# A change to a kernel

A Trainium2 kernel in raw Bass. Each change is traced through the code before it is run; then its result is given, and at the end why.

## The inputs

From the reference program:

~~~python
kernel_name = 'mk_gnn_resnorm_d4_gnn_r8_17ee26'
~~~

The reference program's inputs, by name, type and shape:

~~~text
x: float32 [6250, 64]
src: int32 [200000]
dst: int32 [200000]
edge_attr_32: float32 [200000, 32]
edge_attr_4: float32 [200000, 4]
edge_type_33: int32 [200000]
edge_type_64: int32 [200000]
L0_gnn_w1: float32 [32, 32]
L0_gnn_b1: float32 [32]
L0_gnn_w2: float32 [32, 1024]
L0_gnn_b2: float32 [1024]
L1_gnn_weight: float32 [8, 64, 64]
L1_gnn_w_comp: float32 [64, 8]
L1_gnn_loop_weight: float32 [64, 64]
L1_gnn_bias: float32 [64]
L2_gnn_weight: float32 [64, 64]
L2_gnn_bias: float32 [64]
L3_gnn_relation_emb: float32 [32, 64]
~~~

## The kernel

This version passes the check below. Parts that the changes do not touch are left out, as marked.

~~~python
from contextlib import ExitStack
import concourse.bass as bass
from concourse import mybir
ALU = mybir.AluOpType
ACT = mybir.ActivationFunctionType
F32 = mybir.dt.float32
I32 = mybir.dt.int32
U32 = mybir.dt.uint32
BF16 = mybir.dt.bfloat16
AX = mybir.AxisListType.X
P = 128
N, D, E = 6250, 64, 200000
# ... lines 13 to 15 left out
EP = 125
ET = E // EP
GS = 2 * P
BG = 8
BT = 2 * BG
NG = -(-(E + NC * (GS - 1)) // GS)
NB = -(-NG // BG)
NB += NB % 2
NG = NB * BG
NT = NG * 2
SLOTS = NG * GS
MUL, HID, SH, NBAS, NREL1 = 16, 32, 4, 8, 64
NREL3 = 32
RA = 48
R_SH, R_SRC, R_LANE, R_COEF = 32, 36, 37, 40
# ... lines 31 to 36 left out
CBITS = (NC - 1).bit_length()
PACK = 24 // CBITS
SEED = 2
class Chain:
    def __init__(self, eng, sem):
        self.eng, self.sem, self.n = eng, sem, 0
    def step(self, ins):
        self.n += 1
        ins.then_inc(self.sem, 1)
    def sync(self):
        self.eng.wait_ge(self.sem, self.n)
    def do(self, ins):
        self.step(ins)
        self.sync()
    def restart(self):
        self.eng.sem_clear(self.sem)
        self.n = 0
def hold(eng, turn, sem, val):
    eng.wait_ge(sem, val)
    eng.sem_inc(turn, 1)
def alloc(nc, ctx):
    def sb(name, shape, dt=F32):
        return ctx.enter_context(nc.sbuf_tensor(name, shape, dt))
    def ps(name, shape, dt=F32):
        return ctx.enter_context(nc.psum_tensor(name, shape, dt))
    def sem(name):
        return ctx.enter_context(nc.semaphore(name))
    return sb, ps, sem
def rank_phase(nc, g, x, src, dst, rec_a, rec_b):
    with ExitStack() as ctx:
        sb, ps, sem = alloc(nc, ctx)
# ... lines 68 to 73 left out
        acc = sb("acc", [EP, ET])
# ... lines 75 to 92 left out
        chain_s = sem("rank_chain")
# ... lines 94 to 99 left out
        block = ctx.enter_context(nc.Block())
        @block.gpsimd
        def _(pool):
            imprecise = dict(allow_small_or_imprecise_dtypes=True)
            pool.iota(g["row"][:, :], [[1, P]], base=0, channel_multiplier=0, **imprecise).then_inc(iota_done, 1)
            pool.iota(g["lane"][:, :], [[1, 1]], base=0, channel_multiplier=1, **imprecise).then_inc(iota_done, 1)
            pool.iota(gidx[:, :], [[1, NG]], base=0, channel_multiplier=0, **imprecise).then_inc(iota_done, 1)
            f = fill[:, :].rearrange("p (n r) -> p n r", r=RA)
            pool.memset(f[:, :, 0:R_LANE], 0.0).then_inc(fill_done, 1)
            pool.memset(f[:, :, R_LANE:R_LANE + 1], -1.0).then_inc(fill_done, 1)
            pool.memset(f[:, :, R_LANE + 1:RA], 0.0).then_inc(fill_done, 1)
            f = fill_b[:, :].rearrange("p (n r) -> p n r", r=RB)
            pool.memset(f[:, :, 0:1], -1.0).then_inc(fill_done, 1)
            pool.memset(f[:, :, 1:RB], 0.0).then_inc(fill_done, 1)
        @block.sync
        def _(sp):
# ... lines 116 to 123 left out
            ra = rec_a.rearrange("(p m n) r -> p m (n r)", p=P, n=13)
            rb = rec_b.rearrange("(p m n) r -> p m (n r)", p=P, n=13 * 8)
            m_a, m_b = per, per // 8
            with sp.Fori(0, m_a) as m:
                sp.dma_start(ra[:, bass.ds(m, 1), :], fill[:, :]).then_inc(filled, 16)
            with sp.Fori(0, m_b) as m:
                sp.dma_start(rb[:, bass.ds(m, 1), :], fill_b[:, :]).then_inc(filled, 16)
# ... lines 131 to 168 left out
                    ch.do(dve.tensor_scalar(mask[:, :], high[:, :], g["row"][0:EP, bass.ds(c, 1)], 0.0, ALU.is_equal, ALU.add,
                                            accum_out=count[:, bass.ds(c, 1)]))
# ... lines 171 to 193 left out
                ch.do(dve.scalar_tensor_tensor(out=g["map"][k][:, :], in0=four[:, :, 1], scalar=float(2 ** CBITS),
                                               in1=four[:, :, 0], op0=ALU.mult, op1=ALU.add))
                ch.restart()
                with dve.Fori(0, NC) as c:
                    ch.do(dve.tensor_scalar(mask[:, :], high[:, :], g["row"][0:EP, bass.ds(c, 1)], None, ALU.is_equal))
# ... lines 199 to 202 left out
def scatter_phase(nc, g, ea_t, ea4, type64, type33, w1, b1, w_comp, rec_a, rec_b):
    with ExitStack() as ctx:
        sb, ps, sem = alloc(nc, ctx)
        C = 16
        NBLK = ET // C
        W = C * EP
# ... lines 209 to 224 left out
        p_coef = [ps(f"p_coef{q}", [P, 512]) for q in range(2)]
# ... lines 226 to 231 left out
        chain_s = sem("s_chain")
        typed = sem("typed")
        hots = sem("hots")
# ... lines 235 to 237 left out
        turn = sem("s_turn")
        block = ctx.enter_context(nc.Block())
        @block.sync
        def _(sp):
# ... lines 242 to 245 left out
            with sp.Fori(0, NBLK // 2) as it:
                for q in range(2):
                    b = it * 2 + q
                    sp.wait_ge(edges_done, b + 1)
                    sp.dma_start(eat[q][0:HID, :], ea_t[:, bass.ds(b * W, W)]).then_inc(in_loaded[q], 16)
                    sp.dma_start(t64[q][:, :], type64[:, bass.ds(b * W, W)].broadcast_to([NREL1, W])).then_inc(in_loaded[q], 16)
                    sp.wait_ge(sent[q], it * (32 * C) + 16)
                    sp.dma_start(rec[q][:, :, R_SH:R_SH + SH], ea4[:, bass.ds(b * C, C), :]).then_inc(sh_loaded[q], 16)
# ... lines 254 to 271 left out
        def _(pe):
# ... lines 273 to 276 left out
            pe.sem_inc(edges_done, SEED)
            pe.sem_inc(deg_done, 1)
            with pe.Fori(0, NBLK // 2) as it:
                for q in range(2):
# ... lines 281 to 286 left out
                    for j in range(C):
                        ins = pe.matmul(p_coef[q][0:EP, j * NBAS:(j + 1) * NBAS], oht[q][:, j * EP:(j + 1) * EP], wcs[:, :],
                                        start=True, stop=True)
                    ins.then_inc(edges_done, 1)
                    hold(pe, turn, hots, b + 1)
                    for k in range(2):
                        for j in range(C):
                            ins = pe.matmul(p_deg[k][:, 0:NC], ohl[:, k, j, :], ohh[:, k, j, :], start=False,
                                            stop=False, skip_group_check=True)
                    ins.then_inc(deg_done, 1)
        @block.scalar
        def _(act):
            act.sem_inc(acted, 2 * SEED)
            with act.Fori(0, NBLK // 2) as it:
                for q in range(2):
                    b = it * 2 + q
                    hold(act, turn, edges_done, b + 1 + SEED)
                    hold(act, turn, sent[q], it * (32 * C) + 16)
                    act.activation(rec[q][:, :, 0:HID], p_hid[q][0:EP, :, :], ACT.Silu).then_inc(acted, 1)
                    act.activation(rec[q][:, :, R_COEF:RA], p_coef[q][0:EP, 0:C * NBAS].rearrange("p (c b) -> p c b", b=NBAS),
                                   ACT.Copy).then_inc(acted, 1)
        @block.vector
        def _(dve):
# ... lines 310 to 321 left out
            lane3 = g["row"][0:EP, :].unsqueeze(1).broadcast_to([EP, C, P])
            chunk3 = g["row"][0:EP, 0:NC].unsqueeze(1).broadcast_to([EP, C, NC])
            with dve.Fori(0, NBLK // 2) as it:
                for q in range(2):
# ... lines 326 to 347 left out
                    dve.sem_inc(hots, 1)
# ... lines 349 to 353 left out
def shared(g, names):
    for n in names:
        if n not in g["sems"]:
            g["sems"][n] = g["top"].enter_context(g["nc"].semaphore(n))
# ... lines 358 to 361 left out
        def _(sp):
            for s in sems:
                sp.sem_clear(s)
def bc(ap, shape):
    return ap.broadcast_to(shape)
def store_nodes(sp, table, src, width, done):
    full = (NC - 1) * P
    sp.dma_start(table[0:full, 0:width].rearrange("(c p) d -> p c d", p=P), src[:, 0:NC - 1, 0:width]).then_inc(done, 16)
    rest = min(table.shape[0] - full, P)
    sp.dma_start(table[full:full + rest, 0:width], src[0:rest, NC - 1, 0:width]).then_inc(done, 16)
def norm_phase(nc, g, upd, scale, table, tag, bias=None, relu=False):
    with ExitStack() as ctx:
        sb, ps, sem = alloc(nc, ctx)
        y = sb("y" + tag, [P, NC, D])
        stat = sb("stat" + tag, [P, 4, NC])
        stored = sem("stored" + tag) if table is not None else None
        both = shared(g, ("n_chain", "var_done", "root_done", "x_done"))
        chain_s, var_done, root_done, x_done = both
        ctx.callback(clear_shared, nc, both)
        block = ctx.enter_context(nc.Block())
# ... lines 382 to 404 left out
        def _(act):
            act.wait_ge(var_done, 1)
            act.activation(stat[:, 3, :], stat[:, 2, :], ACT.Sqrt).then_inc(root_done, 1)
        if table is not None:
            @block.sync
            def _(sp):
                sp.wait_ge(x_done, 1)
                store_nodes(sp, table, g["x"], D, stored)
                sp.wait_ge(stored, 32)
def times_phase(nc, g, src, weight, width, dst, tag, w=None):
    with ExitStack() as ctx:
        sb, ps, sem = alloc(nc, ctx)
        K = 7
# ... lines 418 to 423 left out
        both = shared(g, ("staged", "turn_done", "copied", "out_done", "kept", "t_turn"))
        staged, turn_done, copied, out_done, kept, turn = both
        ctx.callback(clear_shared, nc, both)
        block = ctx.enter_context(nc.Block())
        @block.sync
        def _(sp):
            if weight is not None:
                sp.dma_start(w[:, :], weight).then_inc(loaded, 16)
            else:
                sp.sem_inc(loaded, 16)
            sp.wait_ge(loaded, 16)
        @block.vector
        def _(dve):
            dve.sem_inc(kept, 1)
            with dve.Fori(0, NC // K) as i:
                hold(dve, turn, kept, i + 1)
                dve.tensor_copy(stage[:, :, :], src[:, bass.ds(i * K, K), 0:D]).then_inc(staged, 1)
                hold(dve, turn, out_done, i + 1)
                dve.tensor_copy(dst[:, bass.ds(i * K, K), 0:width],
                                p_out[:, 0:K * width].rearrange("p (k d) -> p k d", d=width)).then_inc(kept, 1)
        @block.tensor
        def _(pe):
            pe.wait_ge(loaded, 16)
            with pe.Fori(0, NC // K) as i:
                hold(pe, turn, staged, i + 1)
                for k in range(K):
                    ins = pe.transpose(p_turn[:, k, :], stage[:, k, :], g["ident"][:, :])
                ins.then_inc(turn_done, 1)
                hold(pe, turn, copied, i + 1)
                for k in range(K):
                    ins = pe.matmul(p_out[:, k * width:(k + 1) * width], turned[:, k, :], w[:, :], start=True, stop=True)
                ins.then_inc(out_done, 1)
        @block.scalar
        def _(act):
            with act.Fori(0, NC // K) as i:
                hold(act, turn, turn_done, i + 1)
                act.activation(turned[:, 0:K, :], p_turn[:, 0:K, :], ACT.Copy).then_inc(copied, 1)
def all_blocks(eng, blocks, body):
    with eng.Fori(0, blocks // 2 - 1) as it:
        for q in range(2):
            body(it * 2 + q, q, it, 2)
    for q in range(2):
        body(blocks - 2 + q, q, blocks // 2 - 1, 1 - q)
def chunks(eng, gmap, word):
    v = eng.value_load(gmap[0:1, bass.ds(word, 1)], min_val=0, max_val=2 ** (CBITS * PACK) - 1)
    regs = [eng.to_reg((v >> (CBITS * f)) & (2 ** CBITS - 1)) for f in range(PACK)]
    return [eng.bass.s_assert_within(eng.snap(r), 0, NC - 1,
                                     skip_runtime_bounds_check_because="the map's entries are made with a minimum with NC - 1")
            for r in regs]
def add_groups(dve, ch, chunk, acc, part):
    for k, c in enumerate(chunk):
        at = acc[:, bass.ds(c, 1), :]
        ch.do(dve.tensor_tensor(at, at, part(k), ALU.add))
def product_phase(nc, g, x, w2, b2, rec_a, acc):
    with ExitStack() as ctx:
        sb, ps, sem = alloc(nc, ctx)
# ... lines 480 to 488 left out
        idx = [sb(f"l0_idx{q}", [P, BT], U32) for q in range(2)]
        hot = [sb(f"l0_hot{q}", [P, BT, P]) for q in range(2)]
        xg = [sb(f"l0_xg{q}", [P, BT, D]) for q in range(2)]
# ... lines 492 to 499 left out
        p_sum = ps("l0_sum", [P, BG, D])
        loaded, rec_in = sem("l0_loaded"), [sem(f"rec_in{q}") for q in range(2)]
        gathered = [sem(f"l0_gathered{q}") for q in range(2)]
        turned, kept, rad_done, tile_done, msg_done, sum_done, rec_used, w_done, turn, chain_s, pc, feat_done, split_done, w_split, w_stacked, added = (
            sem("l0_" + n) for n in ("turned", "kept", "rad_done", "tile_done", "msg_done", "sum_done",
                                     "rec_used", "w_done", "turn", "chain", "pool_chain", "feat_done", "split_done", "w_split", "w_stacked", "added"))
        block = ctx.enter_context(nc.Block())
        ra = rec_a.rearrange("(n p k) r -> p n (k r)", p=P, k=2)
        @block.sync
        def _(sp):
# ... lines 510 to 515 left out
            with sp.Fori(0, NB // 2) as it:
                for q in range(2):
                    b = it * 2 + q
                    sp.wait_ge(rec_used, b + 1)
                    sp.dma_start(rec[q][:, :, :].rearrange("p (n k) r -> p n (k r)", k=2),
                                 ra[:, bass.ds(b * BG, BG), :]).then_inc(rec_in[q], 16)
        @block.gpsimd
        def _(pool):
# ... lines 524 to 529 left out
            with pool.Fori(0, NB // 2) as it:
                for q in range(2):
# ... lines 532 to 545 left out
                    ch.step(pool.tensor_copy(g["src_a"][:, bass.ds(b * BT, BT)], rec[q][:, :, R_SRC]))
                    ch.step(pool.tensor_copy(g["lane_a"][:, bass.ds(b * BT, BT)], rec[q][:, :, R_LANE]))
                    ch.sync()
                    for j in range(BT):
                        pool.indirect_dma_start(xg[q][:, j, :], None, x[:, :],
                                                bass.IndirectOffsetOnAxis(ap=idx[q][:, j:j + 1], axis=0)).then_inc(gathered[q], 16)
# ... lines 552 to 568 left out
        def _(act):
            act.sem_inc(kept, SEED)
            with act.Fori(0, NB) as b:
                for k in range(BT // 4):
                    hold(act, turn, turned, b * (BT // 4) + k + 1)
                    hold(act, turn, rad_done, b * BT + 4 * k + 1)
                    act.activation(hid_t[k % 2][:, :, :, :], p_turn[:, :, :, :], ACT.Copy).then_inc(kept, 1)
        @block.tensor
        def _(pe):
            pe.wait_ge(w_done, 1)
            pe.wait_ge(w_stacked, 6 * 16)
            pe.sem_inc(added, 1)
            pe.sem_inc(rad_done, 5)
            Q = BT // 4
            def turn_quad(b, q, k):
                hold(pe, turn, kept, b * Q + (k + SEED))
                for j in range(4):
                    for i in range(2):
                        ins = pe.transpose(p_turn[:, j, i, :], h_stack[q][:, 4 * k + j, i, :, :].rearrange("p a c -> p (a c)"),
                                           ident_b[:, :])
                ins.then_inc(turned, 1)
            def tile(b, j):
                hold(pe, turn, tile_done, b * BT + (j + 1))
                for i in range(2):
                    for h in range(2):
                        ins = pe.matmul(p_rad[j % 2][:, h * 512:(h + 1) * 512], hid_t[j // 4 % 2][:, j % 4, i, :],
                                        w_stack[i][:, h * 512:(h + 1) * 512], start=(i == 0), stop=(i == 1))
                ins.then_inc(rad_done, 1)
# ... lines 597 to 603 left out
            def body(b, q, it, left):
                for j in range(2, BT):
                    if j % 4 == 0:
                        hold(pe, turn, kept, b * Q + (j // 4 + 1 + SEED))
# ... lines 608 to 610 left out
                if left:
                    first_tiles(b + 1, 1 - q, it + q)
                hold(pe, turn, msg_done, b + 1)
                hold(pe, turn, added, b + 1)
                for j in range(BT):
                    ins = pe.matmul(p_sum[:, j // 2, :], hot[q][:, j, :], msg[:, j, :], start=(j % 2 == 0), stop=(j % 2 == 1))
                ins.then_inc(sum_done, 1)
            first_tiles(0, 0, 0)
            all_blocks(pe, NB, body)
        @block.vector
        def _(dve):
            ch = Chain(dve, chain_s)
            alpha = (2.0 * MUL) ** -0.5
            ch.step(dve.tensor_copy(ident_b[:, :], g["ident"][:, :]))
            ch.step(dve.memset(acc[:, :, :], 0.0))
            dve.wait_ge(loaded, 32)
            ch.step(dve.tensor_scalar(w2s[:, 0:MUL * MUL], w2s[:, 0:MUL * MUL], alpha, None, ALU.mult))
            ch.step(dve.tensor_scalar(w2s[:, MUL * MUL:COLS], w2s[:, MUL * MUL:COLS], alpha * 3.0 ** -0.5, None, ALU.mult))
# ... lines 629 to 634 left out
            ch.restart()
            dve.sem_inc(w_done, 1)
            lane3 = bc(g["row"][:, :].unsqueeze(1), [P, BT, P])
            dve.sem_inc(tile_done, SEED)
            dve.sem_inc(rec_used, SEED)
            def hots(q, trip):
                dve.wait_ge(rec_in[q], trip * 16 + 16)
                ch.step(dve.tensor_tensor(hot[q][:, :, :], lane3, bc(rec[q][:, :, R_LANE:R_LANE + 1], [P, BT, P]), ALU.is_equal))
            def products(b, q, j):
# ... lines 644 to 646 left out
                ch.step(dve.tensor_tensor(o[:, 0:48, :].rearrange("p (a w) u -> p a w u", a=3), w[:, 0:3],
                                          bc(f[:, j, 0:3, :].unsqueeze(2), [P, 3, MUL, MUL]), ALU.mult))
                ch.step(dve.tensor_tensor(o[:, 48:96, :].rearrange("p (w i) u -> p w i u", i=3),
                                          bc(w[:, 3].unsqueeze(2), [P, MUL, 3, MUL]),
                                          bc(f[:, j, 3:6, :].unsqueeze(1), [P, MUL, 3, MUL]), ALU.mult))
            def reduce(j, behind):
                dve.wait_ge(chain_s, ch.n - behind)
                ch.step(dve.tensor_reduce(red[:, j, :], prod[j % 3][:, :, :], AX, ALU.add))
            EARLY = BG + 2
            def first_tiles(b, q, add=lambda k: None):
# ... lines 657 to 659 left out
                dve.wait_ge(chain_s, ch.n - 2)
                dve.sem_inc(tile_done, 1)
                reduce(0, 2)
                dve.wait_ge(chain_s, ch.n - 1)
                dve.sem_inc(tile_done, 1)
                for j in range(2, EARLY):
                    products(b, q, j)
                    reduce(j - 1, 2)
                    dve.wait_ge(chain_s, ch.n - 1)
                    dve.sem_inc(tile_done, 1)
                    add(j - 2)
            def body(b, q, it, left):
                for j in range(EARLY, BT):
                    products(b, q, j)
                    reduce(j - 1, 2)
                    dve.wait_ge(chain_s, ch.n - 1)
                    dve.sem_inc(tile_done, 1)
                reduce(BT - 1, 0)
                chunk = [c for w in range(BG // PACK) for c in chunks(dve, g["map"][0], b * (BG // PACK) + w)]
                ch.sync()
                sh1 = rec[q][:, :, R_SH + 1:R_SH + SH]
                m1 = msg[:, :, MUL:D].rearrange("p t (w i) -> p t w i", i=3)
                ch.step(dve.tensor_tensor(msg[:, :, 0:MUL], red[:, :, 0:MUL], red[:, :, MUL:2 * MUL], ALU.add))
                ch.do(dve.tensor_tensor(m1, bc(red[:, :, 32:48].unsqueeze(3), [P, BT, MUL, 3]),
                                        bc(sh1.unsqueeze(2), [P, BT, MUL, 3]), ALU.mult))
                dve.sem_inc(rec_used, 1)
                ch.do(dve.tensor_tensor(msg[:, :, MUL:D], msg[:, :, MUL:D], red[:, :, 48:96], ALU.add))
                dve.sem_inc(msg_done, 1)
                if left:
                    hots(1 - q, it + q)
                def add(k):
                    if k == 0:
                        dve.wait_ge(sum_done, b + 1)
                    at = acc[:, bass.ds(chunk[k], 1), :]
                    ch.step(dve.tensor_tensor(at, at, p_sum[:, k:k + 1, :], ALU.add))
                if left:
                    first_tiles(b + 1, 1 - q, add)
                else:
                    for k in range(BG):
                        add(k)
                        ch.sync()
                ch.sync()
                dve.sem_inc(added, 1)
                ch.restart()
            hots(0, 0)
            first_tiles(0, 0)
            ch.sync()
            ch.restart()
# ... lines 708 to 749 stand in the diff
            with pe.Fori(0, NB // 2) as it:
                for q in range(2):
                    b = it * 2 + q
                    hold(pe, turn, hot_done, b + 1)
                    for k in range(BG):
                        hold(pe, turn, outer_done, b * BG + (k + 1))
                        hold(pe, turn, added, b * BG + (k + 1))
                        for j in range(2):
                            ins = pe.matmul(p_sum[k % 4][:, :], hot[q][:, 2 * k + j, :],
                                            outer[k % 3][:, j, :, :].rearrange("p b d -> p (b d)"), start=(j == 0), stop=(j == 1))
                        ins.then_inc(sum_done, 1)
# ... lines 761 to 787 stand in the diff
                        dve.wait_ge(chain_s, ch.n - 1)
                        add(k - 2)
                        dve.wait_ge(chain_s, ch.n - 1)
                    else:
                        ch.sync()
                    dve.sem_inc(outer_done, 1)
# ... lines 794 to 802 stand in the diff
                ch.sync()
                dve.sem_inc(added, 3)
# ... lines 805 to 811 stand in the diff
        K = NBAS * D // P
        w = sb("basis_w", [P, K, D])
        stage = sb("b_stage", [P, K, P])
        turned = sb("b_turned", [P, K, P])
        p_turn = ps("b_turn", [P, K, P])
        p_out = ps("b_out", [P, D])
        loaded, staged, turn_done, copied, out_done, kept, turn = (sem("b_" + n) for n in (
            "loaded", "staged", "turn_done", "copied", "out_done", "kept", "turn"))
        block = ctx.enter_context(nc.Block())
        @block.sync
        def _(sp):
            sp.dma_start(w[:, :, :], wt.rearrange("(k p) d -> p k d", p=P)).then_inc(loaded, 16)
            sp.wait_ge(loaded, 16)
        @block.vector
        def _(dve):
            dve.sem_inc(kept, 1)
            with dve.Fori(0, NC) as i:
                hold(dve, turn, kept, i + 1)
                dve.tensor_copy(stage[:, :, :].rearrange("p k d -> p (k d)").unsqueeze(1), z[:, bass.ds(i, 1), :]).then_inc(staged, 1)
                hold(dve, turn, out_done, i + 1)
                at = acc[:, bass.ds(i, 1), :]
                dve.tensor_tensor(at, at, p_out[:, :].unsqueeze(1), ALU.add).then_inc(kept, 1)
        @block.tensor
        def _(pe):
            pe.wait_ge(loaded, 16)
            with pe.Fori(0, NC) as i:
                hold(pe, turn, staged, i + 1)
                for k in range(K):
                    ins = pe.transpose(p_turn[:, k, :], stage[:, k, :], g["ident"][:, :])
                ins.then_inc(turn_done, 1)
                hold(pe, turn, copied, i + 1)
                for k in range(K):
                    ins = pe.matmul(p_out[:, :], turned[:, k, :], w[:, k, :], start=(k == 0), stop=(k == K - 1))
                ins.then_inc(out_done, 1)
        @block.scalar
        def _(act):
            with act.Fori(0, NC) as i:
                hold(act, turn, turn_done, i + 1)
                act.activation(turned[:, :, :], p_turn[:, :, :], ACT.Copy).then_inc(copied, 1)
def bias_phase(nc, g, bias, row, tag):
    with ExitStack() as ctx:
        _, _, sem = alloc(nc, ctx)
        done = sem("bias_in" + tag)
        block = ctx.enter_context(nc.Block())
        @block.sync
        def _(sp):
            sp.dma_start(row[:, :], bias.broadcast_to([P, D])).then_inc(done, 16)
            sp.wait_ge(done, 16)
# ... lines 860 to 917 stand in the diff
        chain_s, rooted, degreed, h_done, stored = (sem("sc_" + n) for n in ("chain", "rooted", "degreed", "h_done", "stored"))
        block = ctx.enter_context(nc.Block())
        @block.vector
        def _(dve):
            ch = Chain(dve, chain_s)
            ch.do(dve.tensor_scalar(g["stat"][:, :], g["deg"][1][:, :], 1.0, None, ALU.add))
            dve.sem_inc(degreed, 1)
            dve.wait_ge(rooted, 1)
            ch.do(dve.reciprocal(g["dis"][:, :], g["stat"][:, :]))
            ch.do(dve.tensor_tensor(h[:, :, :], h[:, :, :], bc(g["dis"][:, :].unsqueeze(2), [P, NC, D]), ALU.mult))
            dve.sem_inc(h_done, 1)
        @block.scalar
        def _(act):
            act.wait_ge(degreed, 1)
            act.activation(g["stat"][:, :], g["stat"][:, :], ACT.Sqrt).then_inc(rooted, 1)
        @block.sync
        def _(sp):
            sp.wait_ge(h_done, 1)
            store_nodes(sp, table, h, D, stored)
            sp.wait_ge(stored, 32)
def in_norm_phase(nc, g):
    with ExitStack() as ctx:
        _, _, sem = alloc(nc, ctx)
        chain_s = sem("in_chain")
        block = ctx.enter_context(nc.Block())
        @block.vector
        def _(dve):
            ch = Chain(dve, chain_s)
            ch.do(dve.tensor_scalar(g["stat"][:, :], g["deg"][0][:, :], 1.0, None, ALU.add))
            ch.do(dve.reciprocal(g["stat"][:, :], g["stat"][:, :]))
def add_phase(nc, acc, h, tag):
    with ExitStack() as ctx:
        _, _, sem = alloc(nc, ctx)
        done = sem("add_done" + tag)
        block = ctx.enter_context(nc.Block())
        @block.vector
        def _(dve):
            dve.tensor_tensor(acc[:, :, :], acc[:, :, :], h[:, :, :], ALU.add).then_inc(done, 1)
            dve.wait_ge(done, 1)
def load_src_order(nc, g, rec_b, rel_emb, rel_tab, rel_t):
    with ExitStack() as ctx:
        sb, ps, sem = alloc(nc, ctx)
        rec = sb("b_rec", [P, NG, 2, RB])
        sq = sb("rel_sq", [NREL3, D])
        p_rel = ps("p_rel", [D, NREL3])
        rec_in, rel_in, chain_s, squared, rooted, turned = (sem("ld_" + n) for n in (
            "rec_in", "rel_in", "chain", "squared", "rooted", "turned"))
        block = ctx.enter_context(nc.Block())
        @block.sync
        def _(sp):
            sp.dma_start(rel_tab[:, 0:D], rel_emb).then_inc(rel_in, 16)
            sp.dma_start(rec[:, :, :, :].rearrange("p n k r -> p n (k r)"),
                         rec_b.rearrange("(n p k) r -> p n (k r)", p=P, k=2)).then_inc(rec_in, 16)
        @block.tensor
        def _(pe):
            pe.wait_ge(rel_in, 16)
            pe.transpose(p_rel[:, :], rel_tab[:, 0:D], g["ident"][0:NREL3, 0:NREL3]).then_inc(turned, 1)
        @block.scalar
        def _(act):
            act.wait_ge(squared, 1)
            act.activation(rel_tab[:, D + 1:D + 2], sq[:, 0:1], ACT.Sqrt).then_inc(rooted, 1)
        @block.vector
        def _(dve):
            ch = Chain(dve, chain_s)
            dve.wait_ge(rel_in, 16)
            ch.do(dve.tensor_tensor(sq[:, :], rel_tab[:, 0:D], rel_tab[:, 0:D], ALU.mult))
# ... lines 984 to 995 left out
def point_phase(nc, g, tab, table, tag):
    with ExitStack() as ctx:
        sb, ps, sem = alloc(nc, ctx)
# ... lines 999 to 1001 left out
        both = shared(g, ("pt_chain", "pt_squared", "pt_rooted", "pt_warped", "pt_done"))
        chain_s, squared, rooted, warped, done = both
        ctx.callback(clear_shared, nc, both)
        block = ctx.enter_context(nc.Block())
        @block.vector
        def _(dve):
            ch = Chain(dve, chain_s)
            ch.step(dve.memset(tab[:, :, T_USED:TW], 0.0))
            ch.do(dve.tensor_tensor(sq[:, :, :], tab[:, :, 0:D], tab[:, :, 0:D], ALU.mult))
# ... lines 1011 to 1020 left out
            ch.do(dve.tensor_scalar(t[:, 0, :], t[:, 0, :], -4.0, 4.0, ALU.mult, ALU.add))
            ch.do(dve.tensor_tensor(t[:, 2, :], t[:, 0, :], t[:, 5, :], ALU.mult))
            ch.step(dve.tensor_tensor(tab[:, :, T_ALPHA], t[:, 4, :], t[:, 3, :], ALU.mult))
            ch.step(dve.tensor_tensor(tab[:, :, T_P2], t[:, 4, :], t[:, 4, :], ALU.mult))
# ... lines 1025 to 1031 left out
        def _(act):
            act.wait_ge(squared, 1)
            act.activation(t[:, 2, :], t[:, 1, :], ACT.Sqrt).then_inc(rooted, 1)
            act.wait_ge(rooted, 1)
            act.activation(t[:, 4, :], t[:, 2, :], ACT.Tanh).then_inc(warped, 1)
            act.activation(t[:, 5, :], t[:, 2, :], ACT.Exp, scale=-2.0).then_inc(warped, 1)
        @block.sync
        def _(sp):
            sp.wait_ge(done, 1)
            store_nodes(sp, table, tab, TW, stored)
            sp.wait_ge(stored, 32)
def hop_phase(nc, g, tab, rel_tab, table, acc, tag):
    with ExitStack() as ctx:
        sb, ps, sem = alloc(nc, ctx)
        W, Q = 2 * BT, BT // 2
        NW = NT // W
        idx = [sb(f"h_idx{q}" + tag, [P, W], U32) for q in range(2)]
        hot = [sb(f"h_hot{q}" + tag, [P, W, P]) for q in range(2)]
# ... lines 1050 to 1062 left out
        p_sum = ps("h_sum" + tag, [P, 2 * BG, D])
        gathered = [sem(f"h_gathered{q}" + tag) for q in range(2)]
        both = shared(g, ["h_" + n for n in ("hot_done", "turned", "kept", "picked", "taken", "sum_done", "tails_used", "turn",
                                             "chain", "pool_chain", "asked", "told", "relu_done", "copied", "added")])
# ... lines 1067 to 1069 left out
        block = ctx.enter_context(nc.Block())
        @block.gpsimd
        def _(pool):
            ch = Chain(pool, pc)
            with pool.Fori(0, NW // 2) as it:
                for q in range(2):
                    b = it * 2 + q
                    hold(pool, turn, tails_used, b + 1)
                    ch.do(pool.tensor_copy(idx[q][:, :], g["dst_b"][:, bass.ds(b * W, W)]))
                    for j in range(W):
                        pool.indirect_dma_start(tg[q][:, j, :], None, table[:, :],
                                                bass.IndirectOffsetOnAxis(ap=idx[q][:, j:j + 1], axis=0)).then_inc(gathered[q], 16)
                    ch.restart()
        @block.tensor
        def _(pe):
            def turn_quad(b, q, k):
# ... lines 1086 to 1089 left out
                for j in range(4):
                    ins = pe.transpose(p_rturn[:, j, :], rhot[q][:, 4 * k + j, :], g["ident_b"][:, :])
                ins.then_inc(turned, 1)
            def pick(b, q):
                hold(pe, turn, hot_done, b * 2 + 1)
                turn_quad(b, q, 0)
                for k in range(Q):
# ... lines 1097 to 1102 left out
                    if k % 2 == 0:
                        chunk = chunks(pe, g["map"][1], b * (2 * BG // PACK) + k // 2)
# ... lines 1105 to 1108 left out
                    for j in range(4):
                        ins = pe.matmul(p_rel[:, j, 0:D + 2], rhot_t[k % 2][:, j, :], rel_tab[:, :], start=True, stop=True)
                    ins.then_inc(picked, 1)
            def body(b, q, it, left):
                if left:
                    pick(b + 1, 1 - q)
                hold(pe, turn, added, b + 1)
                for j in range(W):
                    if j % BT == 0:
                        hold(pe, turn, relu_done, b * 2 + (j // BT + 1))
                    ins = pe.matmul(p_sum[:, j // 2, :], hot[q][:, j, :], v1[:, j, :], start=(j % 2 == 0), stop=(j % 2 == 1))
                    if j % BT == BT - 1:
                        ins.then_inc(sum_done, 1)
# ... lines 1122 to 1126 left out
        def _(act):
            def keep(b, k):
                hold(act, turn, turned, b * Q + (k + 1))
                act.activation(hot_t[k % 2][:, :, :], p_turn[k % 2][:, :, :], ACT.Copy).then_inc(copied, 1)
                act.activation(rhot_t[k % 2][:, :, :], p_rturn[:, :, :], ACT.Copy).then_inc(copied, 1)
# ... lines 1132 to 1134 left out
            def quad(b, q, k):
# ... lines 1136 to 1138 left out
                act.activation(hg[q][:, 4 * k:4 * k + 4, :], p_head[k % 2][:, :, 0:T_USED], ACT.Copy).then_inc(copied, 1)
                act.activation(rg[q][:, 4 * k:4 * k + 4, :], p_rel[:, :, 0:D + 2], ACT.Copy).then_inc(copied, 1)
# ... lines 1141 to 1143 left out
            def body(b, q, it, left):
# ... lines 1145 to 1167 left out
            act.sem_inc(kept, SEED)
# ... lines 1169 to 1174 left out
        def _(dve):
# ... lines 1176 to 1178 left out
            dve.sem_inc(tails_used, SEED)
            dve.sem_inc(added, 1)
            lane3 = bc(g["row"][:, :].unsqueeze(1), [P, BT, P])
# ... lines 1182 to 1184 left out
            def hots(q, b, half):
                z, cols = slice(half * BT, half * BT + BT), bass.ds(b * W + half * BT, BT)
                ch.step(tt(hot[q][:, z, :], lane3, bc(g["lane_b"][:, cols].unsqueeze(2), [P, BT, P]), ALU.is_equal))
                ch.step(tt(rhot[q][:, z, :], rel3, bc(g["rel_b"][:, cols].unsqueeze(2), [P, BT, NREL3]), ALU.is_equal))
                ch.sync()
                dve.sem_inc(hot_done, 1)
# ... lines 1191 to 1194 left out
            def tails(q, it):
                dve.wait_ge(gathered[q], it * (16 * W) + 16 * W)
# ... lines 1197 to 1214 left out
            def body(b, q, it, left):
                h, t, r = hg[q], tg[q], rg[q]
                def op(f):
                    for half in range(2):
# ... lines 1219 to 1227 left out
                        if ch.n > 1:
                            dve.wait_ge(chain_s, ch.n - 1)
# ... lines 1230 to 1348 left out
                chunk = []
# ... lines 1350 to 1356 left out
                for half in range(2):
                    dve.wait_ge(sum_done, b * 2 + (half + 1))
# ... lines 1359 to 1363 left out
                dve.sem_inc(added, 1)
# ... lines 1365 to 1371 left out
def unit_phase(nc, g, acc, ent, tab, tag):
    with ExitStack() as ctx:
        sb, ps, sem = alloc(nc, ctx)
        sq = sb("u_sq" + tag, [P, NC, D])
        t = sb("u_t" + tag, [P, 3, NC])
        both = shared(g, ("u_chain", "u_squared", "u_rooted"))
        chain_s, squared, rooted = both
        ctx.callback(clear_shared, nc, both)
        block = ctx.enter_context(nc.Block())
# ... lines 1381 to 1395 left out
        def _(act):
            act.wait_ge(squared, 1)
            act.activation(t[:, 1, :], t[:, 0, :], ACT.Sqrt).then_inc(rooted, 1)
def copy_phase(nc, pairs, tag):
    with ExitStack() as ctx:
        _, _, sem = alloc(nc, ctx)
        done = sem("copy_done" + tag)
        block = ctx.enter_context(nc.Block())
        @block.vector
        def _(dve):
            for a, b in pairs:
                dve.tensor_copy(a, b).then_inc(done, 1)
            dve.wait_ge(done, len(pairs))
def run(nc, x, src, dst, ea_t, ea4, type33, type64, w1, b1, w2, b2, wt, w_comp, loop_w, bias1, w_l2, bias2, rel_emb, out):
# ... lines 1410 to 1414 left out
    with ExitStack() as top:
        sb, _, _ = alloc(nc, top)
        g = {"nc": nc, "top": top, "sems": {}, "x": sb("x_nodes", [P, NC, D]), "row": sb("row", [P, P]), "lane": sb("lane", [P, 1]),
             "ident": sb("ident", [P, P]), "inv_out": sb("inv_out", [P, NC]), "map": [None, sb("map1", [1, NG // PACK], I32)]}
        acc = sb("acc_nodes", [P, NC, D])
# ... lines 1420 to 1500 left out
~~~

## The check

Each version is built for the chip and then run in the instruction-level simulator with its race detector on. The run must end, and the outputs must be finite and agree with the reference within bounds. A version can fail by a data race, a semaphore race, a deadlock, NaN or inf, wrong values, a read of memory that it has not written, or a refusal by the build. The simulator fills memory that was never written with NaN and refuses most reads of bytes that still belong to an earlier tile.

## Change 1, to the kernel above

~~~diff
--- before.py
+++ after.py
@@ -708,42 +708,57 @@
             all_blocks(dve, NB, body)
             ch.do(dve.tensor_scalar(g["inv_out"][:, :], g["deg"][1][:, :], 1.0, None, ALU.max))
             ch.do(dve.reciprocal(g["inv_out"][:, :], g["inv_out"][:, :]))
+def quad_blocks(eng, blocks, body):
+    with eng.Fori(0, blocks // 4 - 1) as it:
+        for u in range(4):
+            body(it * 4 + u, u, it, 2)
+    for u in range(4):
+        body(blocks - 4 + u, u, blocks // 4 - 1, 1 if u < 3 else 0)
 def relation_phase(nc, g, table, rec_a, z):
     with ExitStack() as ctx:
         sb, ps, sem = alloc(nc, ctx)
-        idx = [sb(f"l1_idx{q}", [P, BT], U32) for q in range(2)]
-        coef = [sb(f"coef{q}", [P, BT, NBAS]) for q in range(2)]
+        idx = [sb(f"l1_idx{u}", [P, BT], U32) for u in range(4)]
+        coef = [sb(f"coef{u}", [P, BT, NBAS]) for u in range(4)]
         hot = [sb(f"l1_hot{q}", [P, BT, P]) for q in range(2)]
-        xg = [sb(f"l1_xg{q}", [P, BT, D]) for q in range(2)]
+        xg = [sb(f"l1_xg{u}", [P, BT, D]) for u in range(4)]
         outer = [sb(f"outer{k}", [P, 2, NBAS, D]) for k in range(3)]
         p_sum = [ps(f"l1_sum{k}", [P, NBAS * D]) for k in range(4)]
-        coef_in = [sem(f"coef_in{q}") for q in range(2)]
-        gathered = [sem(f"l1_gathered{q}") for q in range(2)]
-        hot_done, outer_done, sum_done, block_done, turn, chain_s, pc, added = (
-            sem("l1_" + n) for n in ("hot_done", "outer_done", "sum_done", "block_done", "turn", "chain", "pool_chain", "added"))
+        p_coef = [ps(f"l1_pcoef{q}", [P, 512]) for q in range(2)]
+        p_row = ps("l1_row", [P, 512])
+        coef_in = [sem(f"coef_in{u}") for u in range(4)]
+        gathered = [sem(f"l1_gathered{u}") for u in range(4)]
+        row_ready, coef_ready, coef_used, idx_ready, hot_done, outer_done, sum_done, turn, chain_s, added = (
+            sem("l1_" + n) for n in ("row_ready", "coef_ready", "coef_used", "idx_ready", "hot_done", "outer_done", "sum_done",
+                                     "turn", "chain", "added"))
         block = ctx.enter_context(nc.Block())
         ra = rec_a.rearrange("(n p k) r -> p n k r", p=P, k=2)
         @block.sync
         def _(sp):
-            with sp.Fori(0, NB // 2) as it:
-                for q in range(2):
-                    b = it * 2 + q
-                    sp.wait_ge(block_done, b + 1)
+            sp.sem_inc(coef_ready, 4)
+            with sp.Fori(0, NB // 4) as it:
+                for u in range(4):
+                    b = it * 4 + u
+                    sp.wait_ge(coef_ready, b + 1)
                     for k in range(2):
-                        sp.dma_start(coef[q][:, :, :].rearrange("p (n k) r -> p n k r", k=2)[:, :, k, :],
-                                     ra[:, bass.ds(b * BG, BG), k, R_COEF:RA]).then_inc(coef_in[q], 16)
+                        sp.dma_start(coef[u][:, :, :].rearrange("p (n k) r -> p n k r", k=2)[:, :, k, :],
+                                     ra[:, bass.ds(b * BG, BG), k, R_COEF:RA]).then_inc(coef_in[u], 16)
+        @block.scalar
+        def _(act):
+            act.activation(p_row[:, 0:P], g["row"][:, :], ACT.Copy).then_inc(row_ready, 1)
+            with act.Fori(0, NB // 4) as it:
+                for u in range(4):
+                    b = it * 4 + u
+                    hold(act, turn, coef_in[u], it * 32 + 32)
+                    hold(act, turn, coef_used, b + 1)
+                    act.activation(p_coef[u % 2][:, 0:BT * NBAS].rearrange("p (t n) -> p t n", n=NBAS), coef[u][:, :, :], ACT.Copy).then_inc(coef_ready, 1)
         @block.gpsimd
         def _(pool):
-            ch = Chain(pool, pc)
-            with pool.Fori(0, NB // 2) as it:
-                for q in range(2):
-                    b = it * 2 + q
-                    hold(pool, turn, block_done, b + 1)
-                    ch.do(pool.tensor_copy(idx[q][:, :], g["src_a"][:, bass.ds(b * BT, BT)]))
-                    ch.restart()
+            with pool.Fori(0, NB // 4) as it:
+                for u in range(4):
+                    hold(pool, turn, idx_ready, it * 4 + (u + 1))
                     for j in range(BT):
-                        pool.indirect_dma_start(xg[q][:, j, :], None, table[:, :],
-                                                bass.IndirectOffsetOnAxis(ap=idx[q][:, j:j + 1], axis=0)).then_inc(gathered[q], 16)
+                        pool.indirect_dma_start(xg[u][:, j, :], None, table[:, :],
+                                                bass.IndirectOffsetOnAxis(ap=idx[u][:, j:j + 1], axis=0)).then_inc(gathered[u], 16)
         @block.tensor
         def _(pe):
             pe.sem_inc(sum_done, SEED)
@@ -761,27 +776,31 @@
         @block.vector
         def _(dve):
             ch = Chain(dve, chain_s)
+            for u in range(4):
+                dve.tensor_copy(idx[u][:, :], g["src_a"][:, u * BT:(u + 1) * BT]).then_inc(idx_ready, 1)
             ch.do(dve.memset(z[:, :, :], 0.0))
             ch.restart()
-            dve.sem_inc(block_done, SEED)
+            dve.sem_inc(coef_used, SEED)
             dve.sem_inc(added, 4)
-            lane3 = bc(g["row"][:, :].unsqueeze(1), [P, BT, P])
+            dve.wait_ge(row_ready, 1)
+            lane3 = bc(p_row[:, 0:P].unsqueeze(1), [P, BT, P])
             def hots(q, b):
                 ch.do(dve.tensor_tensor(hot[q][:, :, :], lane3, bc(g["lane_a"][:, bass.ds(b * BT, BT)].unsqueeze(2), [P, BT, P]),
                                         ALU.is_equal))
                 dve.sem_inc(hot_done, 1)
-            def body(b, q, it, left):
+            def body(b, u, it, left):
                 chunk = []
                 def add(k):
                     dve.wait_ge(sum_done, b * BG + (k + 1 + SEED))
                     at = z[:, bass.ds(chunk[k], 1), :]
                     ch.step(dve.tensor_tensor(at, at, p_sum[k % 4][:, :].unsqueeze(1), ALU.add))
-                dve.wait_ge(gathered[q], it * (16 * BT) + 16 * BT)
-                dve.wait_ge(coef_in[q], it * 32 + 32)
+                dve.wait_ge(gathered[u], it * (16 * BT) + 16 * BT)
+                dve.wait_ge(coef_ready, b + 5)
+                pc = p_coef[u % 2][:, 0:BT * NBAS].rearrange("p (t n) -> p t n", n=NBAS)
                 for k in range(BG):
                     two = slice(2 * k, 2 * k + 2)
-                    ch.step(dve.tensor_tensor(outer[k % 3][:, :, :, :], bc(coef[q][:, two, :].unsqueeze(3), [P, 2, NBAS, D]),
-                                              bc(xg[q][:, two, :].unsqueeze(2), [P, 2, NBAS, D]), ALU.mult))
+                    ch.step(dve.tensor_tensor(outer[k % 3][:, :, :, :], bc(pc[:, two, :].unsqueeze(3), [P, 2, NBAS, D]),
+                                              bc(xg[u][:, two, :].unsqueeze(2), [P, 2, NBAS, D]), ALU.mult))
                     if k % PACK == 0:
                         chunk.extend(chunks(dve, g["map"][0], b * (BG // PACK) + k // PACK))
                     if k >= 2:
@@ -794,9 +813,11 @@
                     if k >= 3:
                         dve.sem_inc(added, 1)
                 ch.sync()
-                dve.sem_inc(block_done, 1)
+                dve.sem_inc(coef_used, 1)
+                if left == 2:
+                    dve.tensor_copy(idx[u][:, :], g["src_a"][:, bass.ds((b + 4) * BT, BT)]).then_inc(idx_ready, 1)
                 if left:
-                    hots(1 - q, b + 1)
+                    hots((u + 1) % 2, b + 1)
                 for k in (BG - 2, BG - 1):
                     ch.sync()
                     add(k)
@@ -805,7 +826,7 @@
                 ch.restart()
             hots(0, 0)
             ch.restart()
-            all_blocks(dve, NB, body)
+            quad_blocks(dve, NB, body)
 def basis_phase(nc, g, z, wt, acc):
     with ExitStack() as ctx:
         sb, ps, sem = alloc(nc, ctx)
@@ -860,58 +881,65 @@
 def spread_phase(nc, g, table, acc):
     with ExitStack() as ctx:
         sb, ps, sem = alloc(nc, ctx)
-        idx = [sb(f"l2_idx{q}", [P, BT], U32) for q in range(2)]
+        idx = [sb(f"l2_idx{u}", [P, BT], U32) for u in range(4)]
         hot = [sb(f"l2_hot{q}", [P, BT, P]) for q in range(2)]
-        xg = [sb(f"l2_xg{q}", [P, BT, D]) for q in range(2)]
+        xg = [sb(f"l2_xg{u}", [P, BT, D]) for u in range(4)]
         p_sum = [ps(f"l2_sum{q}", [P, BG, D]) for q in range(2)]
-        gathered = [sem(f"l2_gathered{q}") for q in range(2)]
-        hot_done, sum_done, added, turn, chain_s, pc = (
-            sem("l2_" + n) for n in ("hot_done", "sum_done", "added", "turn", "chain", "pool_chain"))
-        block = ctx.enter_context(nc.Block())
+        p_row = ps("l2_row", [P, 512])
+        gathered = [sem(f"l2_gathered{u}") for u in range(4)]
+        row_ready, idx_ready, hot_done, sum_done, added, turn, chain_s = (
+            sem("l2_" + n) for n in ("row_ready", "idx_ready", "hot_done", "sum_done", "added", "turn", "chain"))
+        block = ctx.enter_context(nc.Block())
+        @block.scalar
+        def _(act):
+            act.activation(p_row[:, 0:P], g["row"][:, :], ACT.Copy).then_inc(row_ready, 1)
         @block.gpsimd
         def _(pool):
-            ch = Chain(pool, pc)
-            with pool.Fori(0, NB // 2) as it:
-                for q in range(2):
-                    b = it * 2 + q
-                    hold(pool, turn, sum_done, b + 1)
-                    ch.do(pool.tensor_copy(idx[q][:, :], g["src_a"][:, bass.ds(b * BT, BT)]))
-                    ch.restart()
+            with pool.Fori(0, NB // 4) as it:
+                for u in range(4):
+                    hold(pool, turn, idx_ready, it * 4 + (u + 1))
                     for j in range(BT):
-                        pool.indirect_dma_start(xg[q][:, j, :], None, table[:, :],
-                                                bass.IndirectOffsetOnAxis(ap=idx[q][:, j:j + 1], axis=0)).then_inc(gathered[q], 16)
+                        pool.indirect_dma_start(xg[u][:, j, :], None, table[:, :],
+                                                bass.IndirectOffsetOnAxis(ap=idx[u][:, j:j + 1], axis=0)).then_inc(gathered[u], 16)
         @block.tensor
         def _(pe):
-            pe.sem_inc(sum_done, SEED)
-            with pe.Fori(0, NB // 2) as it:
-                for q in range(2):
-                    b = it * 2 + q
+            with pe.Fori(0, NB // 4) as it:
+                for u in range(4):
+                    b = it * 4 + u
                     hold(pe, turn, hot_done, b + 1)
-                    hold(pe, turn, gathered[q], it * (16 * BT) + 16 * BT)
+                    hold(pe, turn, gathered[u], it * (16 * BT) + 16 * BT)
                     hold(pe, turn, added, b + 1)
                     for j in range(BT):
-                        ins = pe.matmul(p_sum[q][:, j // 2, :], hot[q][:, j, :], xg[q][:, j, :], start=(j % 2 == 0),
+                        ins = pe.matmul(p_sum[u % 2][:, j // 2, :], hot[u % 2][:, j, :], xg[u][:, j, :], start=(j % 2 == 0),
                                         stop=(j % 2 == 1))
                     ins.then_inc(sum_done, 1)
         @block.vector
         def _(dve):
             ch = Chain(dve, chain_s)
+            for u in range(4):
+                dve.tensor_copy(idx[u][:, :], g["src_a"][:, u * BT:(u + 1) * BT]).then_inc(idx_ready, 1)
             ch.do(dve.memset(acc[:, :, :], 0.0))
             ch.restart()
             dve.sem_inc(added, SEED)
-            lane3 = bc(g["row"][:, :].unsqueeze(1), [P, BT, P])
-            with dve.Fori(0, NB // 2) as it:
-                for q in range(2):
-                    b = it * 2 + q
-                    dve.wait_ge(sum_done, b + 1)
-                    ch.do(dve.tensor_tensor(hot[q][:, :, :], lane3,
-                                            bc(g["lane_a"][:, bass.ds(b * BT, BT)].unsqueeze(2), [P, BT, P]), ALU.is_equal))
-                    dve.sem_inc(hot_done, 1)
-                    chunk = [c for w in range(BG // PACK) for c in chunks(dve, g["map"][0], b * (BG // PACK) + w)]
-                    dve.wait_ge(sum_done, b + 1 + SEED)
-                    add_groups(dve, ch, chunk, acc, lambda k: p_sum[q][:, k:k + 1, :])
-                    ch.restart()
-                    dve.sem_inc(added, 1)
+            dve.wait_ge(row_ready, 1)
+            lane3 = bc(p_row[:, 0:P].unsqueeze(1), [P, BT, P])
+            def hots(q, b):
+                ch.do(dve.tensor_tensor(hot[q][:, :, :], lane3,
+                                        bc(g["lane_a"][:, bass.ds(b * BT, BT)].unsqueeze(2), [P, BT, P]), ALU.is_equal))
+                dve.sem_inc(hot_done, 1)
+            def body(b, u, it, left):
+                if left:
+                    hots((u + 1) % 2, b + 1)
+                chunk = [c for w in range(BG // PACK) for c in chunks(dve, g["map"][0], b * (BG // PACK) + w)]
+                dve.wait_ge(sum_done, b + 1)
+                if left == 2:
+                    dve.tensor_copy(idx[u][:, :], g["src_a"][:, bass.ds((b + 4) * BT, BT)]).then_inc(idx_ready, 1)
+                add_groups(dve, ch, chunk, acc, lambda k: p_sum[u % 2][:, k:k + 1, :])
+                ch.restart()
+                dve.sem_inc(added, 1)
+            hots(0, 0)
+            ch.restart()
+            quad_blocks(dve, NB, body)
 def scale_phase(nc, g, h, table):
     with ExitStack() as ctx:
         _, _, sem = alloc(nc, ctx)
~~~

### Trace

1. The diff, hunk by hunk.
- Hunk 1: adds `quad_blocks`. In `relation_phase`, `idx`, `coef`, `xg`, `coef_in` and `gathered` go from 2 to 4. New PSUM `p_coef[2]` and `p_row`; new semaphores `row_ready`, `coef_ready`, `coef_used`, `idx_ready`; `block_done` and `pc` removed. A ScalarE block copies `row` and `coef` into PSUM. Pool only gathers.
- Hunk 2: DVE fills `idx[0..3]`, seeds `coef_used`, and reads `lane3` and `pc` from PSUM.
- Hunk 3: `coef_used` increment, refill of `idx[u]`, `hots((u + 1) % 2, b + 1)`.
- Hunk 4: `quad_blocks(dve, NB, body)`.
- Hunk 5: the same scheme in `spread_phase`; the `sum_done` seed is removed, and `hots` for b+1 is issued before the wait on `sum_done`.

2. Is NB a multiple of 4? The definition of NC is left out. `N = 6250` over 128 partitions gives 49, which agrees with `NC // K` for `K = 7`. NG = ceil((200000 + 49·255)/256) = ceil(212495/256) = 831, NB = ceil(831/8) = 104. NG = 832 is also 13·64, matching `n=13`. So `NB // 4` = 26: 25 loop trips cover b = 0..99 and the tail covers 100..103 with `it` = 25 and `left` = 1, 1, 1, 0. PE in `relation_phase` keeps 52 trips of 2, and q = b % 2 = u % 2.

3. PSUM banks. Relation: four `p_sum` of 512 fp32 each, two `p_coef`, one `p_row`: 7 banks of 8. Spread: two `p_sum` of 8·64 = 512 fp32 and `p_row`: 3 banks. Each tensor fills a whole bank.

4. Operand legality. The Trainium skill, "PSUM — Partial Sum Buffer", states that a VectorE instruction may take at most one tensor input from PSUM, and that ScalarE writes there need a 4-byte dtype. `hots` reads `p_row` (PSUM) and `lane_a`; the allocation of `lane_a` is left out, but Pool writes it, so it is not PSUM. The outer product reads `pc` (PSUM) and `xg[u]` (SBUF). Both ScalarE copies write fp32. Pool and DMA touch no PSUM tensor.

5. `p_row`: written once by ScalarE with `.then_inc(row_ready, 1)`; `dve.wait_ge(row_ready, 1)` precedes `hots(0, 0)` in both phases. Only columns 0:P are written and read.

6. `coef[u]` overwrite. SP seeds `coef_ready` with 4 and waits for b+1. For b = 4 it needs 5, which is the seed plus ScalarE's copy of block 0, the only reader of `coef[0]`. For b = 103 it needs 104, which is copy 99. ScalarE waits `coef_in[u]` ≥ it·32+32, two DMAs per trip, and the next pair on that slot is not issued until the copy is done.

7. Can `coef_ready` be met by different increments? The seed comes from SP and the rest from ScalarE. ScalarE's first increment follows `coef_in[0]` ≥ 32, which follows DMAs that SP issues after `sp.sem_inc(coef_ready, 4)`. The seed is therefore first on every schedule. `dve.wait_ge(coef_ready, b + 5)` means copy b is complete; the last wait is 108 = 4 + 104. Are two ScalarE increments ever in flight together? Copy b+1 can follow copy b, but both are engine-attached on a strict FIFO queue, with `hold` waits between them.

8. `p_coef[u % 2]` reuse. ScalarE holds on `coef_used` ≥ b+1 with seed 2. For b = 2 it needs 3, which DVE gives after `ch.sync()` ending block 0's products. While ScalarE writes `p_coef[1]`, DVE reads `p_coef[0]`, a different bank. Columns 0:128 are written and read. The last wait, 104, needs block 101.

9. Relation `idx[u]` and `xg[u]`. The first four copies raise `idx_ready` to 4, and Pool waits for it·4+u+1. The refill for b+4 comes after `dve.wait_ge(gathered[u], it * (16 * BT) + 16 * BT)`, so all 16 gathers that read `idx[u]` have landed (256 on trip 0). It also comes after `ch.sync()`, so DVE's reads of `xg[u]` are complete before Pool may gather again. Count: 4 + 100 = 104 increments, and Pool's last wait is 25·4+4 = 104. The largest source column is (99+4)·16+16 = 1664 = NT. One slot has one batch in flight, so `gathered[u]` is exact.

10. The unchained refill and its DVE neighbours. It reads `src_a` and writes `idx[u]`; the following `hots` and `add` touch neither. Is DVE's rewrite of `idx[u]` ordered after its own earlier write? The earlier copy raised `idx_ready`, Pool waited, the gathers raised `gathered[u]`, and DVE waited on that.

11. Relation `hot` reuse. `hots((u + 1) % 2, b + 1)` overwrites what PE read in block b−1. The last `add` of block b−1 waited `sum_done` ≥ (b−1)·8+7+1+SEED, the final matmul group of that block. The removed `block_done` guarded only `coef`, `idx` and `xg`, handled in steps 6 and 9.

12. Spread `hot`. In body b, `hots` writes `hot[(b+1) % 2]`, last read by PE in block b−1. Body b−1 waited `sum_done` ≥ b, which without the seed is exactly block b−1's last matmul. For b = 0, `hot[1]` is fresh. `hot_done` reaches 1 + 103 = 104, PE's last wait. The Trainium skill, "TensorE: Matmul & The Clock Gate", states that matmuls end in program order, so the increment on the last one covers all 16.

13. Spread `idx`, `xg`, `p_sum`. The refill follows `dve.wait_ge(sum_done, b + 1)`. PE's block b began after its hold on `gathered[u]` and has finished reading `xg[u]`, so both buffers are free; the order for `idx[u]` runs through PE. PE holds `added` ≥ b+1 with seed 2: b = 2 needs body 0's increment, issued after the last `ch.do` read of `p_sum[0]`. DVE reads bank b % 2 while PE writes the other.

14. Chain clears. `hots(0, 0)` then `ch.restart()` leaves `ch.n` = 0 at loop entry. Each spread body ends on a `ch.do` before the clear. The refill increments `idx_ready`, not the chain.

15. Deadlock. Block 0 needs `hot_done` 1, `gathered[0]` 256 and `added` 1, all reachable from seeds. Relation block 0 needs `coef_used` 1 from DVE's seed and `coef_ready` 5. `hots(b+1)` waits on nothing from PE.

16. Budgets. SBUF grows by about 9 KiB per partition in each phase; the total cannot be formed, because some of the allocations in `run` are left out. Relation gains 6 semaphores and spread 3; those totals are left out too. Each DVE trip now holds four bodies with `chunks`, two calls per body (CBITS 6, PACK 4). The Trainium skill does not say how many registers an engine has, so a refusal here is possible but not shown.

17. Weighing. No race, miscount or illegal operand follows from the printed lines. The remaining risk is a build refusal over registers or space, then the two-source `coef_ready`, ordered in step 7. The riskiest new access is the spread refill of `idx[u]`, which frees Pool to overwrite `xg[u]`; `dve.wait_ge(sum_done, b + 1)` closes it. The forecast is a pass.

Verdict before the run: it passes the check (chance of passing: 66 in 100).

### Result

The version passed the check. It also gave the right result on a Trainium2 chip.

## Why change 1 passed

A near version failed with a data race:

~~~text
PsumBankConflict: PSUM bank conflict (core 0): DVE READ(l1_pcoef) and the earlier Activation WRITE(l1_pcoef) both use PSUM bank 4, partitions 0-31, and nothing orders them: the earlier instruction is Activation instruction #620 and engine DVE is only synchronized with Activation instructions through #619.
Prior Instruction I-3342 : ACT Activation out=[dt.float32@l1_pcoef_set+128:[[256, 128], [1, 128]]] in=[dt.float32@coef1_set:[[128, 128], [1, 128]], 0, 1, 0] func=ActivationFunctionType.Copy  update:S[l1_coef_ready]++1
[cut]
~~~

From that version to this one:

~~~diff
--- before.py
+++ after.py
@@ -724,5 +724,5 @@
         outer = [sb(f"outer{k}", [P, 2, NBAS, D]) for k in range(3)]
         p_sum = [ps(f"l1_sum{k}", [P, NBAS * D]) for k in range(4)]
-        p_coef = ps("l1_pcoef", [P, 2, BT, NBAS])
+        p_coef = [ps(f"l1_pcoef{q}", [P, 512]) for q in range(2)]
         p_row = ps("l1_row", [P, 512])
         coef_in = [sem(f"coef_in{u}") for u in range(4)]
@@ -751,5 +751,5 @@
                     hold(act, turn, coef_in[u], it * 32 + 32)
                     hold(act, turn, coef_used, b + 1)
-                    act.activation(p_coef[:, u % 2, :, :], coef[u][:, :, :], ACT.Copy).then_inc(coef_ready, 1)
+                    act.activation(p_coef[u % 2][:, 0:BT * NBAS].rearrange("p (t n) -> p t n", n=NBAS), coef[u][:, :, :], ACT.Copy).then_inc(coef_ready, 1)
         @block.gpsimd
         def _(pool):
@@ -797,7 +797,8 @@
                 dve.wait_ge(gathered[u], it * (16 * BT) + 16 * BT)
                 dve.wait_ge(coef_ready, b + 5)
+                pc = p_coef[u % 2][:, 0:BT * NBAS].rearrange("p (t n) -> p t n", n=NBAS)
                 for k in range(BG):
                     two = slice(2 * k, 2 * k + 2)
-                    ch.step(dve.tensor_tensor(outer[k % 3][:, :, :, :], bc(p_coef[:, u % 2, two, :].unsqueeze(3), [P, 2, NBAS, D]),
+                    ch.step(dve.tensor_tensor(outer[k % 3][:, :, :, :], bc(pc[:, two, :].unsqueeze(3), [P, 2, NBAS, D]),
                                               bc(xg[u][:, two, :].unsqueeze(2), [P, 2, NBAS, D]), ALU.mult))
                     if k % PACK == 0:
~~~

The weakest place is the double buffer `p_coef`. ScalarE holds only on `coef_in[u]` and on `coef_used` ≥ b+1 with a seed of 2, so its copy of block b+1 may run while DVE still reads block b. Nothing orders those two accesses, so they must lie in different PSUM banks. The line `p_coef = [ps(f"l1_pcoef{q}", [P, 512]) for q in range(2)]` ensures that: each buffer is 512 fp32, one whole 2 KiB bank.

The near version had `ps("l1_pcoef", [P, 2, BT, NBAS])`, 256 fp32 or 1 KiB per partition, so both halves shared one bank. Its message shows the write at `l1_pcoef_set+128` with source `coef1_set`, the half `u % 2` = 1, in bank 4. DVE was synchronized through #619 and the write was #620, so the read is likely block 0's product on half 0, after `dve.wait_ge(coef_ready, b + 5)`.

The deciding rule comes from the Trainium skill, "PSUM — Partial Sum Buffer", and the message agrees: two engines on one bank and quadrant collide even at disjoint columns, with status 1004 and wrong reads or dropped writes. The near version on a chip: not run.

The trace in hindsight. Step 8 decided it, with step 3: DVE reads `p_coef[0]` while ScalarE writes `p_coef[1]`, a different bank, and `coef_used` orders the reuse two blocks later. Step 3's "Each tensor fills a whole bank" and its 7 of 8 banks recount correctly. One figure in step 16 is off: about 9 KiB per partition holds for `relation_phase` (8 KiB of `xg`, 1 KiB of `coef`, 128 bytes of `idx`), but `spread_phase` has no `coef` and grows by about 8 KiB.

Step 2 inferred NC = 49 from left-out lines, and step 4 inferred the memory of `lane_a`. Step 16 left SBUF space, semaphore count and registers open; the build accepted the kernel, which settles all three. The two-source `coef_ready` of step 7 raised no semaphore race. Step 17 named the spread refill of `idx[u]` as riskiest, while the near version failed at `p_coef`.

To carry over. When a change double-buffers data in PSUM between ScalarE and VectorE and the seed lets the writer run a block ahead, check that each buffer has its own 2 KiB bank. Disjoint columns of one bank and quadrant still collide.
